# A change to a kernel

A Trainium2 kernel in raw Bass. Each change is traced through the code before it is run; then its result is given, and at the end why.

## The inputs

From the reference program:

~~~python
kernel_name = 'mk_gnn_preln_d2_gnn_r32_714f70'
~~~

The reference program's inputs, by name, type and shape:

~~~text
x: float32 [3125, 128]
src: int32 [53125]
dst: int32 [53125]
L0_gnn_W_in: float32 [128, 128]
L0_gnn_b_in: float32 [128]
L0_gnn_W1: float32 [128, 256]
L0_gnn_b1: float32 [256]
L0_gnn_W2: float32 [256, 128]
L0_gnn_b2: float32 [128]
L0_gnn_clearance: float32 [1]
L1_gnn_W1: float32 [128, 128]
L1_gnn_b1: float32 [128]
L1_gnn_W2: float32 [128, 128]
L1_gnn_b2: float32 [128]
~~~

## The kernel

This version passes the check below. Parts that the changes do not touch are left out, as marked.

~~~python
from contextlib import ExitStack
import concourse.bass as bass
from concourse import mybir
F32 = mybir.dt.float32
F16 = mybir.dt.float16
I32 = mybir.dt.int32
ALU = mybir.AluOpType
ACT = mybir.ActivationFunctionType
AX = mybir.AxisListType
NODES = 3125
P = 128
FULL = NODES // P
LAST = NODES - FULL * P
TILES = FULL + 1
SHORT = TILES - 1
STACK = 64
EDGES = 53125
FEAT = 128
HID = 256
STEPS = 12
DT = 0.5
EPS = 1e-5
GROUP_TILES = 4
GROUPS = [(0, 4), (4, 4), (8, 4), (12, 4), (16, 4), (21, 4), (20, 1)]
NG = len(GROUPS)
TAIL = NG - 1
SPANS = [(k0 * P, min(nt * P, NODES - k0 * P)) for k0, nt in GROUPS]
K_ORDER = [(k, g) for g, (k0, nt) in enumerate(GROUPS[:TAIL]) for k in range(k0, k0 + nt) if k != SHORT]
K_ORDER += [(SHORT, TAIL - 1), (GROUPS[TAIL][0], TAIL)]
WIN = 5
WINDOWS = NODES // WIN
WQ = 125
WCOLS = WINDOWS // WQ
WROW = TILES * WIN
SLOTS = 128
CHUNK = EDGES // WQ
BANK_WIN = 4
BANKS = 3
BATCH = BANKS * BANK_WIN
BATCHES = WINDOWS // BATCH
RUN = 2
EVERY = 4
TURN_AT = [2 + EVERY * g for g in range(NG)]
PROD_AT = [b + EVERY // 2 for b in TURN_AT]
LO_AT = [b + 4 for b in PROD_AT]
ENTRY_BATCHES = (LO_AT[-1] + 2) // 2 * 2
PACK = 4096
LANES = 32
BLOCK = NODES // 5
HALVES = [(0, 313), (313, BLOCK - 313)]
SUB = 5
TURNS = CHUNK // SUB
OPEN = 1
SCRATCH = TILES * FEAT + 512 + 128 + 1024 + 256 + 512
SPLIT_TOP = 14
LN_SCALE = 2.0**11
ROW_BOUND = 12.0
def gnn_kernel(nc, x, src, dst, W_in, b_in, W1, b1, W2, b2, clearance, G1, gb1, G2, gb2, out):
    ctx = ExitStack()
    with ctx:
        def sb(name, shape, dt):
            return ctx.enter_context(nc.sbuf_tensor(name, shape, dt))
        def sem(name):
            return ctx.enter_context(nc.semaphore(name))
        rdeg_dram = nc.dram_tensor("rdeg_scratch", (NODES,), F32).ap()
        dinv_dram = nc.dram_tensor("dinv_scratch", (NODES,), F32).ap()
        deg_dram = nc.dram_tensor("deg_scratch", (NODES,), F32).ap()
        packed_dram = nc.dram_tensor("packed_scratch", (EDGES,), I32).ap()
        x2_dram = nc.dram_tensor("x2_scratch", (NODES, FEAT), F32).ap()
        rest_dram = nc.dram_tensor("rest_scratch", (TILES, P, NODES), F16).ap()
        adj_flat = sb("adj", [P, TILES * NODES + 1], F16)
        adj = adj_flat[:, 0:TILES * NODES].rearrange("p (k d) -> p k d", k=TILES)
        state = sb("state", [P, TILES, FEAT], F32)
        hi = sb("hi", [P, TILES, FEAT], F16)
        lo = sb("lo", [P, TILES, FEAT], F16)
        w_in = sb("w_in", [FEAT, FEAT], F32)
        w1 = sb("w1", [FEAT, HID], F32)
        w2 = sb("w2", [FEAT, 2, FEAT], F32)
        wg = sb("wg", [FEAT, 2, FEAT], F32)
        bias = sb("bias", [P, 4, FEAT], F32)
# ... lines 81 to 86 left out
        at = [0]
        def col(n):
            at[0] += n
            return cols[:, at[0] - n:at[0]]
# ... lines 91 to 99 left out
        scale = col(STEPS + 1)
# ... lines 101 to 105 left out
        ln_a = col(TILES)
        ln_b = col(TILES)
# ... lines 108 to 121 left out
        hid = [scratch[:, o:o + 1024].rearrange("p (h n) -> p h n", h=2),
               scratch[:, o + 1024:o + 1280].rearrange("p (h n) -> p h n", h=2)]
# ... lines 124 to 171 left out
        def place(n, like=room):
            o[0] += n
            return like[:, o[0] - n:o[0]]
# ... lines 175 to 177 left out
        first = place(1)
# ... lines 179 to 200 left out
        ps = ctx.enter_context(nc.psum_tensor("ps", [128, 8, 512], F32))
        ps_agg = [ps[:, 0, :], ps[:, 1, :], ps[:, 2, :]]
        ps_hid = [ps[:, 3, :], ps[:, 4, :]]
        ps_out = [ps[:, 5, :], ps[:, 6, :]]
        s_x = [sem(f"x_loaded{g}") for g in range(NG)]
        s_w = sem("weights_loaded")
        s_dst = sem("destinations_loaded")
# ... lines 208 to 247 left out
        s_now = sem("step_scales_ready")
        s_hi = sem("hi_ready")
        s_lo = sem("lo_ready")
        s_agg = sem("sums_over_edges_ready")
        s_aggT = sem("means_ready")
        s_hid = sem("hidden_products_ready")
        s_gelu = sem("gelu_ready")
# ... lines 255 to 275 left out
        s_fac = sem("x2_factors_ready")
        s_x2o = [sem(f"x2_stored{g}") for g in range(NG)]
        s_x2i = [sem(f"x2_reloaded{g}") for g in range(NG)]
        s_dinv = [sem(f"dinv_row_loaded{g}") for g in range(NG)]
        s_t = sem("norm_rows_ready")
        s_z = sem("second_layer_rows_ready")
        c_hi = [sem(f"gcn{n}_hi_ready") for n in range(2)]
        c_lo = [sem(f"gcn{n}_split_ready") for n in range(2)]
        c_agg = [sem(f"gcn{n}_sums_ready") for n in range(2)]
# ... lines 285 to 290 left out
        s_diag = sem("loops_added")
# ... lines 292 to 296 left out
        def rows(t, dram, g):
            k0, nt = GROUPS[g]
            k1 = min(k0 + nt, FULL)
            pairs = [(t[:, k0:k1, :], dram[k0 * P:k1 * P, :].rearrange("(k p) f -> p k f", p=P))]
            if k0 + nt == TILES:
                pairs.append((t[0:LAST, SHORT, :], dram[FULL * P:NODES, :]))
            return pairs
        def parts(g):
            return 2 if sum(GROUPS[g]) == TILES else 1
        def tiles_of(t, g):
            k0, nt = GROUPS[g]
            return t[:, k0:k0 + nt, :].rearrange("p k f -> p (k f)")
        def window_layout(a):
            return a.rearrange("(g q d) -> q g d", g=WCOLS, q=WQ)
# ... lines 311 to 426 left out
                def stream_rest(turn, g):
                    c0, n = SPANS[g]
                    with pool.Fori(0, TILES) as k:
                        pool.wait_ge(s_restu, (turn * NG + g) * TILES + k + OPEN)
                        pool.dma_start(rest_tile[:, 0:n],
                                       rest_dram[bass.ds(k, 1), :, c0:c0 + n].rearrange("k p d -> p (k d)")
                                       ).then_inc(s_rest[g], 16)
# ... lines 434 to 437 left out
        def _(pe):
# ... lines 439 to 454 left out
            def degree_total():
                pe.wait_ge(s_deg, 1)
                nc.tensor.matmul(ps[0:1, 6, 64:65], deg_sum[0:WQ, :], ones_col[0:WQ, :], start=True, stop=True
                                 ).then_inc(s_degsum, 1)
            def entry_transpose(g):
                k0, nt = GROUPS[g]
                pe.wait_ge(s_y, g + 1)
                if g == 0:
                    pe.wait_ge(s_flag, 1)
                else:
                    pe.wait_ge(s_yTc, g)
                for i in range(nt):
                    mm = nc.tensor.transpose(ps[:, 6, i * P:(i + 1) * P], state[:, k0 + i, :], ident[:, :])
                mm.then_inc(s_yT, 1)
            def entry_product(g):
                k0, nt = GROUPS[g]
                pe.wait_ge(s_b_in, 32)
                pe.wait_ge(s_yTc, g + 1)
                if g >= 1:
                    pe.wait_ge(s_upd, g)
                nc.tensor.matmul(ps[:, 7, 0:nt * FEAT], ones_row, bias[0:1, 0:1, :].broadcast_to((1, nt, FEAT)),
                                 start=True, stop=False)
                for i in range(nt):
                    mm = nc.tensor.matmul(ps[:, 7, i * FEAT:(i + 1) * FEAT], yT[g % 2][:, i, :], w_in[:, :],
                                          start=False, stop=(i == nt - 1))
                mm.then_inc(s_e, 1)
            def window(buf, w, bank, place):
                b, i_ = w // RUN, w % RUN
                target = bank[:, 0:BANK_WIN * WROW].rearrange("p (k c) -> p k c", k=TILES)
                return nc.tensor.matmul(target[:, :, place * WIN:(place + 1) * WIN], Lb[buf][:, b, :, i_],
                                        Rb[buf][:, b, :, i_].rearrange("p (k d) -> p k d", d=WIN),
                                        start=True, stop=True)
            def multiply(u, i):
                pe.wait_ge(s_lr[u], i + 1)
                pe.wait_ge(s_ev[u], i + OPEN)
                for w in range(BATCH):
                    mm = window(u, w, ps[:, 3 * u + w // BANK_WIN, :], w % BANK_WIN)
                mm.then_inc(s_mm[u], 1)
# ... lines 493 to 503 left out
            pe.wait_ge(s_last[0], 1)
            window(0, 0, ps[:, 6, :], 0).then_inc(s_last[1], 1)
            missed = pe.value_load(flag[0:1, 0:1], min_val=0, max_val=1)
            with pe.If(missed != 0):
                pe.wait_ge(s_last[2], 1)
                pe.wait_ge(g_conv, 1)
                def tile_sum(j, number, left):
                    first = (j * (TILES + 1) + number) * TURNS
                    pe.wait_ge(g_ready, first + 1)
                    for b, (c0, n) in enumerate(HALVES):
                        nc.tensor.matmul(ps[:, b, 0:n], g_zero, c625[:, c0:c0 + n], start=True, stop=False)
                    with pe.Fori(0, TURNS) as c:
                        pe.wait_ge(g_ready, first + c + 1)
                        for s in range(SUB):
                            for b, (c0, n) in enumerate(HALVES):
                                mm = nc.tensor.matmul(ps[:, b, 0:n], left(s), gR[:, s, c0:c0 + n],
                                                      start=False, stop=False)
                        mm.then_inc(g_done, 1)
                    for b, (c0, n) in enumerate(HALVES):
                        mm = nc.tensor.matmul(ps[:, b, 0:n], g_zero, c625[:, c0:c0 + n], start=False, stop=True)
                    mm.then_inc(g_tile, 1)
                with pe.Fori(0, 5) as j:
                    with pe.Fori(0, TILES) as k:
# ... lines 527 to 529 left out
                    pe.wait_ge(g_kept, j * TILES + TILES + OPEN)
                    tile_sum(j, TILES, lambda s: g_one)
                pe.wait_ge(g_degk, 5 + OPEN)
            def edge_sums(turn, g, split, first):
                c0, n = SPANS[g]
                bank = ps_agg[2 if g == TAIL else g % 2][:, 0:n]
                for at, (k, owner) in enumerate(K_ORDER):
                    if g == 0:
                        pe.wait_ge(split, first + owner + 1)
                        if k == SHORT:
                            pe.wait_ge(s_pair, 16)
                    if k == K_ORDER[-1][0]:
                        with pe.If(missed != 0):
                            with pe.Fori(0, TILES) as r:
                                pe.wait_ge(s_rest[g], (turn * TILES + r + 1) * 16)
                                nc.tensor.matmul(bank, hi[:, bass.ds(r, 1), :].rearrange("p k f -> p (k f)"),
                                                 rest_tile[:, 0:n], start=False, stop=False)
                                nc.tensor.matmul(bank, lo[:, bass.ds(r, 1), :].rearrange("p k f -> p (k f)"),
                                                 rest_tile[:, 0:n], start=False, stop=False).then_inc(s_restu, 1)
                    nc.tensor.matmul(bank, hi[:, k, :], adj[:, k, c0:c0 + n], start=(at == 0), stop=False)
                    if k != SHORT:
                        mm = nc.tensor.matmul(bank, lo[:, k, :], adj[:, k, c0:c0 + n], start=False,
                                              stop=(k == K_ORDER[-1][0]))
                return mm
            pe.wait_ge(s_last[2], 1)
            pe.wait_ge(s_w, 16 * 8)
            def step(t):
                def hidden(g):
                    n = SPANS[g][1]
                    pe.wait_ge(s_aggT, t * NG + g + 1 + OPEN)
                    pe.wait_ge(s_gelu, t * 2 * NG + 2 * g + OPEN)
                    for h in range(2):
                        nc.tensor.matmul(ps_hid[h][:, 0:n], w1[:, h * FEAT:(h + 1) * FEAT],
                                         agg[g == TAIL][:, 0:n], start=True, stop=True).then_inc(s_hid, 1)
                def outputs(g):
                    nt = GROUPS[g][1]
                    pe.wait_ge(s_gelu, t * 2 * NG + 2 * g + 2 + OPEN)
                    pe.wait_ge(s_tanh, t * NG + (g if g < TAIL else 0) + OPEN)
                    for i in range(nt):
                        for h in range(2):
                            mm = nc.tensor.matmul(ps_out[g == TAIL][:, i * FEAT:(i + 1) * FEAT],
                                                  hid[g == TAIL][:, h, i * P:(i + 1) * P], w2[:, h, :],
                                                  start=(h == 0), stop=(h == 1))
                    mm.then_inc(s_out, 1)
                for g in range(NG):
                    pe.wait_ge(s_aggT, t * NG + max(g - 1, 0) + OPEN)
                    edge_sums(t, g, s_lo, t * NG).then_inc(s_agg, 1)
                    if g >= 2:
                        outputs(g - 2)
                    if g >= 1:
                        hidden(g - 1)
                hidden(TAIL)
                outputs(TAIL - 1)
                outputs(TAIL)
            with pe.Fori(0, STEPS - 1) as t:
                step(t)
            step(STEPS - 1)
            for layer in range(2):
                def product(g):
                    nt = GROUPS[g][1]
                    pe.wait_ge(c_aggT[layer], g + 1)
                    if 0 < g < TAIL:
                        pe.wait_ge(c_use[layer], g)
                    for i in range(nt):
                        mm = nc.tensor.matmul(ps_out[g == TAIL][:, i * FEAT:(i + 1) * FEAT],
                                              agg[g == TAIL][:, i * P:(i + 1) * P], wg[:, layer, :],
                                              start=True, stop=True)
                    mm.then_inc(c_out[layer], 1)
                for g in range(NG):
                    if 2 <= g < TAIL:
                        pe.wait_ge(c_aggT[layer], g - 1)
                    if layer == 0:
                        pe.wait_ge(s_diag, g + 1)
                    edge_sums(STEPS + layer, g, c_lo[layer], 0).then_inc(c_agg[layer], 1)
                    if g >= 1:
                        product(g - 1)
                    if layer == 0 and g == 3:
                        pe.wait_ge(s_sq, 1)
                        nc.tensor.matmul(ps[:, 7, 0:1], ones_all, top[:, 0:1], start=True, stop=True).then_inc(s_sqT, 1)
                product(TAIL)
        @block.scalar
        def _(act):
            def split_hi(group, state_count, factor):
                act.wait_ge(s_upd, state_count)
                nc.scalar.activation(tiles_of(hi, group), tiles_of(state, group), ACT.Copy, scale=factor
                                     ).then_inc(s_hi, 1)
            for done in (*s_ev, s_gelu, s_tanh):
                act.sem_inc(done, OPEN)
            with nc.allow_non_contiguous_dma("one float on every partition"):
                act.dma_start(decay, clearance.rearrange("(a f) -> a f", a=1).broadcast_to((128, 1))).then_inc(s_decay, 16)
            act.dma_start(w_in[:, :], W_in).then_inc(s_b_in, 16)
            act.dma_start(bias[0:1, 0, :], b_in.rearrange("(a f) -> a f", a=1)).then_inc(s_b_in, 16)
            act.wait_ge(s_packed_out, 32)
            act.dma_start(w1[:, :], W1).then_inc(s_w, 16)
            act.dma_start(w2[:, :, :], W2.rearrange("(h p) f -> p h f", p=FEAT)).then_inc(s_w, 16)
            act.dma_start(wg[:, 0, :], G1).then_inc(s_w, 16)
# ... lines 626 to 631 left out
            def slot_edges(g):
                act.wait_ge(s_keysT, g + 1)
                nc.scalar.activation(edge_i[:, g * WQ:(g + 1) * WQ], ps[:, g, 0:WQ], ACT.Relu).then_inc(s_edge, 1)
            def slot_keys(g):
                act.wait_ge(s_bits, g + 1)
                q = slice(g * WQ, (g + 1) * WQ)
                nc.scalar.activation(key_l[:, q], row_i[:, q], ACT.Copy)
                nc.scalar.activation(key_r[:, q], lane_i[:, q], ACT.Copy).then_inc(s_kc, 1)
# ... lines 640 to 646 left out
            def entry_copy(g):
                nt = GROUPS[g][1]
                act.wait_ge(s_yT, g + 1)
                if g >= 2:
                    act.wait_ge(s_e, g - 1)
                nc.scalar.activation(yT[g % 2][:, 0:nt, :], ps[:, 6, 0:nt * P].rearrange("p (k f) -> p k f", f=P),
                                     ACT.Relu).then_inc(s_yTc, 1)
            def entry_tanh(g):
                act.wait_ge(s_e, g + 1)
                nc.scalar.activation(tiles_of(state, g), ps[:, 7, 0:GROUPS[g][1] * FEAT], ACT.Tanh).then_inc(s_upd, 1)
            def evict(u, i):
                act.wait_ge(s_mm[u], i + 1 + OPEN)
                nc.scalar.activation(
                    adj[:, :, bass.ds((i * 2 + u) * BATCH * WIN, BATCH * WIN)].rearrange(
                        "p k (b c) -> p b k c", b=BANKS),
                    ps[:, 3 * u:3 * u + 3, 0:BANK_WIN * WROW].rearrange(
                        "p b (k c) -> p b k c", k=TILES), ACT.Copy).then_inc(s_ev[u], 1)
            for b in range(ENTRY_BATCHES):
                evict(b % 2, b // 2)
# ... lines 666 to 674 left out
            nc.scalar.activation(
                adj[:, :, NODES - WIN:NODES],
                ps[:, 6, 0:BANK_WIN * WROW].rearrange("p (k c) -> p k c", k=TILES)[:, :, 0:WIN],
                ACT.Copy).then_inc(s_last[2], 1)
            act.wait_ge(s_deg1, 1)
            nc.scalar.activation(root[0:WQ, :], root[0:WQ, :], ACT.Sqrt).then_inc(s_sqrt, 1)
            def step(t, last):
                def gelu(g):
                    n = SPANS[g][1]
                    act.wait_ge(s_out, t * NG + (g if g < TAIL else 0) + OPEN)
                    for h in range(2):
                        act.wait_ge(s_hid, t * 2 * NG + 2 * g + h + 1 + OPEN)
                        nc.scalar.activation(hid[g == TAIL][:, h, 0:n], ps_hid[h][:, 0:n], ACT.Gelu,
                                             bias=b1c[:, h:h + 1], scale=now_unscale
                                             ).then_inc(s_gelu, 1)
                def tanh(g):
                    n = GROUPS[g][1] * FEAT
                    act.wait_ge(s_bias, t * NG + g + 1)
                    act.wait_ge(s_upd, (t + 1) * NG + g)
                    nc.scalar.activation(act_out[:, 0:n], ps_out[g == TAIL][:, 0:n], ACT.Tanh
                                         ).then_inc(s_tanh, 1)
                def next_hi(g):
                    split_hi(g, (t + 1) * NG + g + 1, next_scale[:, :])
                def norm_rows(g, batch_):
                    k0, nt = GROUPS[g]
                    act.wait_ge(s_fac, batch_)
                    act.wait_ge(s_x2o[g], 16 * parts(g))
                    for k in range(k0, k0 + nt):
                        last_ = nc.scalar.activation(state[:, k, :], state[:, k, :], ACT.Relu,
                                                     bias=ln_b[:, k:k + 1], scale=ln_a[:, k:k + 1])
                    last_.then_inc(s_t, 1)
                def norm_hi(g):
                    act.wait_ge(s_t, g + 1)
                    nc.scalar.activation(tiles_of(hi, g), tiles_of(state, g), ACT.Copy).then_inc(c_hi[0], 1)
                act.wait_ge(s_now, t + 1)
                for g in range(1, NG):
                    if last and g == TAIL:
                        norm_rows(3, 2)
                        act.wait_ge(s_agg, (t + 1) * NG)
                        norm_hi(0)
                    if g >= 2:
                        tanh(g - 2)
                    gelu(g - 1)
                    if last and g == 4:
                        for b in range(3):
                            norm_rows(b, 1)
                if last:
                    norm_hi(1)
                    gelu(TAIL)
                    norm_hi(2)
                    tanh(TAIL - 1)
                    norm_hi(3)
                    tanh(TAIL)
                    for g in range(4, NG):
                        norm_rows(g, 3)
                        norm_hi(g)
                else:
                    gelu(TAIL)
                    act.wait_ge(s_agg, (t + 1) * NG)
                    for g in range(3):
                        next_hi(g)
                    tanh(TAIL - 1)
                    for g in range(3, TAIL - 1):
                        next_hi(g)
                    tanh(TAIL)
                    for g in range(TAIL - 1, NG):
                        next_hi(g)
# ... lines 742 to 744 left out
            act.wait_ge(s_top, 1)
            act.wait_ge(c_agg[0], NG)
            for g in range(NG):
                act.wait_ge(s_z, g + 1)
                nc.scalar.activation(tiles_of(hi, g), tiles_of(state, g), ACT.Copy, scale=top[:, 2:3]
                                     ).then_inc(c_hi[1], 1)
        @block.vector
        def _(dve):
            chain = [0]
            def link(ins):
                chain[0] += 1
                ins.then_inc(s_v, 1)
                dve.wait_ge(s_v, chain[0])
            V = nc.vector
# ... lines 759 to 789 left out
            def power_of_two(dst_, inverse, src_):
                link(V.tensor_scalar(dst_.bitcast(I32), src_.bitcast(I32), 0x7F800000, None, ALU.bitwise_and))
                link(V.tensor_scalar(inverse.bitcast(I32), dst_.bitcast(I32), -1.0, float(254 << 23),
                                     ALU.mult, ALU.add))
# ... lines 794 to 798 left out
            def row_statistics(g):
                k0, nt = GROUPS[g]
                for k in range(k0, k0 + nt):
                    last_ = V.bn_stats(stats[:, k, :], state[:, k, :])
                return last_
            def variances():
                for k in range(TILES):
                    last_ = V.bn_aggr(mv[:, k, :], stats[:, k, :])
                link(last_)
                return V.tensor_scalar(ln_b[:, :], mv[:, :, 1], EPS, None, ALU.add)
            def key_group(g):
                dve.wait_ge(s_wedges[g], 16)
                V.tensor_scalar(wedge[:, g, :], wedge_i[:, g, :], wbase[:, g:g + 1], float(LANES * 1023), ALU.subtract,
                                ALU.min).then_inc(s_keys, 1)
            def key_fields(g):
                dve.wait_ge(s_edge, g + 1)
                q = slice(g * WQ, (g + 1) * WQ)
                V.tensor_scalar(row_i[:, q], edge_i[:, q], P - 1, None, ALU.bitwise_and)
                V.tensor_scalar(lane_i[:, q], edge_i[:, q], 7, None, ALU.arith_shift_right).then_inc(s_bits, 1)
            for g in range(NG):
                dve.wait_ge(s_x[g], 16 * parts(g))
                last = row_statistics(g)
                if g >= 2:
# ... lines 822 to 826 left out
            def degree_steps():
                dve.wait_ge(s_kc, WCOLS)
                for d in range(WIN + 1):
                    last_ = V.tensor_scalar(steps16[:, d, :], key_r, float(LANES * d + 1), None, ALU.is_ge)
                last_.then_inc(s_steps, 1)
            def degrees():
                dve.wait_ge(s_counted, 1)
                sums = ps[0:WQ, 6, 0:WCOLS * (WIN + 1)].rearrange("p (g d) -> p g d", d=WIN + 1)
                link(V.tensor_copy(root[0:WQ, :].rearrange("p (g d) -> p g d", d=WIN), sums[:, :, 1:WIN + 1]))
                link(V.tensor_tensor(deg[0:WQ, :].rearrange("p (g d) -> p g d", d=WIN), sums[:, :, 0:WIN],
                                     root[0:WQ, :].rearrange("p (g d) -> p g d", d=WIN), ALU.subtract))
                V.tensor_reduce(deg_sum[0:WQ, :], deg[0:WQ, :], AX.X, ALU.add).then_inc(s_deg, 1)
            def norm_factors():
                dve.wait_ge(s_std, 1)
                link(V.reciprocal(ln_a[:, :], ln_a[:, :]))
                V.scalar_tensor_tensor(out=ln_b[:, :], in0=mv[:, :, 0], scalar=-1.0, in1=ln_a[:, :], op0=ALU.mult,
                                       op1=ALU.mult).then_inc(s_ln, 1)
            def lo_of(group, values, factor):
                k0, nt = GROUPS[group]
                k1 = min(k0 + nt, FULL)
                if k1 < k0 + nt:
                    V.scalar_tensor_tensor(out=hi[STACK:P, SHORT, :], in0=values[0:STACK, SHORT, :],
                                           scalar=factor[0:STACK, :] if factor is not None else 1.0,
                                           in1=hi[0:STACK, SHORT, :], op0=ALU.mult, op1=ALU.subtract)
                return V.scalar_tensor_tensor(out=lo[:, k0:k1, :], in0=values[:, k0:k1, :],
                                              scalar=factor if factor is not None else 1.0,
                                              in1=hi[:, k0:k1, :], op0=ALU.mult, op1=ALU.subtract)
            def split_lo(group, hi_count, factor):
                dve.wait_ge(s_hi, hi_count)
                lo_of(group, state, factor).then_inc(s_lo, 1)
            def bias_of(row_, nt):
                return bias[:, row_:row_ + 1, :].broadcast_to((P, nt, FEAT))
            def one_hots(u, first_window, nw):
                b, w = max(nw // RUN, 1), min(nw, RUN)
                for buf, keys, counts in ((Lb[u], key_l, count_l), (Rb[u], key_r, count_r)):
                    m = buf.shape[2]
                    k_ = keys[:, bass.ds(first_window, nw)].rearrange("p (b o w) -> p b o w", o=1, w=w)
                    c_ = counts[:, :, 0:w].rearrange("p (o i) w -> p o i w", o=1)
                    last_ = V.tensor_tensor(buf[:, 0:b, :, 0:w], c_.broadcast_to((128, b, m, w)),
                                            k_.broadcast_to((128, b, m, w)), ALU.is_equal)
                return last_
            def batch(u, i):
                dve.wait_ge(s_mm[u], i + OPEN)
                one_hots(u, (i * 2 + u) * BATCH, BATCH).then_inc(s_lr[u], 1)
# ... lines 871 to 900 left out
                def turns(j, number, with_left):
                    first_turn = (j * (TILES + 1) + number) * TURNS
                    with dve.Fori(0, TURNS) as c:
                        dve.wait_ge(g_conv, j * per_block + number + 2)
                        dve.wait_ge(g_done, first_turn + c + OPEN)
                        for s in range(SUB):
                            at_ = bass.ds(c * SUB + s, 1)
                            if with_left:
                                V.tensor_scalar(gL[:, s, :], c625[:, 0:128], e_sk[:, at_], None, ALU.is_equal)
                            last_ = V.tensor_scalar(gR[:, s, :], c625, e_dst[:, at_], None, ALU.is_equal)
                        last_.then_inc(g_ready, 1)
                    dve.wait_ge(g_tile, j * (TILES + 1) + number + 1)
# ... lines 913 to 944 left out
            def step(t, last):
                def means(g):
                    c0, n_ = SPANS[g]
                    dve.wait_ge(s_agg, t * NG + g + 1)
                    dve.wait_ge(s_hid, t * 2 * NG + (2 * g if g < TAIL else 0) + OPEN)
                    V.tensor_tensor(agg[g == TAIL][:, 0:n_], ps_agg[2 if g == TAIL else g % 2][:, 0:n_],
                                    row[:, c0:c0 + n_], ALU.mult).then_inc(s_aggT, 1)
                def add_bias(g):
                    nt = GROUPS[g][1]
                    dve.wait_ge(s_out, t * NG + g + 1 + OPEN)
                    p_ = ps_out[g == TAIL][:, 0:nt * FEAT].rearrange("p (k f) -> p k f", f=FEAT)
                    V.tensor_tensor(p_, p_, bias_of(1, nt), ALU.add).then_inc(s_bias, 1)
                def update(g):
                    n_ = GROUPS[g][1] * FEAT
                    dve.wait_ge(s_tanh, t * NG + g + 1 + OPEN)
                    V.scalar_tensor_tensor(out=tiles_of(state, g), in0=tiles_of(state, g), scalar=now_keep,
                                           in1=act_out[:, 0:n_], op0=ALU.mult, op1=ALU.add).then_inc(s_upd, 1)
                def next_lo(g):
                    split_lo(g, (t + 1) * NG + g + 1, next_scale[:, :])
                dve.wait_ge(s_hi, (t + 1) * NG)
                dve.wait_ge(s_lo, (t + 1) * NG)
                V.tensor_scalar(now_unscale, unscale[:, bass.ds(t, 1)], 1.0, None, ALU.mult)
                V.tensor_scalar(next_scale, scale[:, bass.ds(t + 1, 1)], 1.0, None, ALU.mult).then_inc(s_now, 1)
                if last:
                    last_step(means, add_bias, update)
                    return
                for g in range(TAIL):
                    if g >= 2:
                        add_bias(g - 2)
                        update(g - 2)
                    means(g)
                means(TAIL)
                add_bias(TAIL - 2)
                update(TAIL - 2)
                dve.wait_ge(s_now, t + 1)
                for g in range(3):
                    next_lo(g)
                add_bias(TAIL - 1)
                update(TAIL - 1)
                for g in range(3, TAIL - 1):
                    next_lo(g)
                add_bias(TAIL)
                update(TAIL)
                next_lo(TAIL - 1)
                dve.wait_ge(s_hi, (t + 2) * NG)
                V.tensor_copy(now_keep, keep)
                next_lo(TAIL)
            span = NODES + P
            def add_loops(g):
                k0, nt = GROUPS[g]
                k1 = min(k0 + nt, FULL)
                diag = adj_flat[:, k0 * span:k1 * span].rearrange("p (k r) -> p k r", r=span)[:, :, 0:P]
                last_ = V.tensor_tensor(diag, diag, ident[:, :].rearrange("p (o d) -> p o d", o=1).broadcast_to((P, k1 - k0, P)),
                                        ALU.add)
                if k1 < k0 + nt:
                    for p0 in (0, STACK):
                        corner = adj_flat[p0:p0 + LAST, FULL * span:FULL * span + LAST]
                        last_ = V.tensor_tensor(corner, corner, ident[p0:p0 + LAST, p0:p0 + LAST], ALU.add)
                last_.then_inc(s_diag, 1)
            def add_input(g):
                k0, nt = GROUPS[g]
                k1 = min(k0 + nt, FULL)
                dve.wait_ge(s_upd, STEPS * NG + g + 1)
                dve.wait_ge(s_xr[g], 16 * parts(g))
                if k1 < k0 + nt:
                    V.scalar_tensor_tensor(out=state[0:LAST, SHORT, :], in0=state[0:LAST, SHORT, :], scalar=DT,
                                           in1=xload[0:LAST, SHORT, :], op0=ALU.mult, op1=ALU.add)
                V.scalar_tensor_tensor(out=state[:, k0:k1, :], in0=state[:, k0:k1, :], scalar=DT,
                                       in1=xload[:, k0:k1, :], op0=ALU.mult, op1=ALU.add).then_inc(s_x2, 1)
                dve.wait_ge(s_x2, g + 1)
                for i in range(nt):
                    last_ = V.bn_stats(stats2[:, g % 3 * 4 + i, :], state[:, k0 + i, :])
                link(last_)
                for i in range(nt):
                    last_ = V.bn_aggr(mv[:, k0 + i, :], stats2[:, g % 3 * 4 + i, :])
                last_.then_inc(s_x2a, 1)
                dve.wait_ge(s_x2a, g + 1)
            def row_factors(k0, k1):
                k_ = slice(k0, k1)
                a_, b_, t_ = ln_a[:, k_], ln_b[:, k_], guess[:, k_]
                link(V.tensor_scalar(b_, mv[:, k_, 1], EPS, None, ALU.add))
                link(V.tensor_scalar(t_.bitcast(I32), b_.bitcast(I32), 1, None, ALU.arith_shift_right))
                link(V.tensor_scalar(a_.bitcast(I32), t_.bitcast(I32), -1.0, float(0x5F3759DF), ALU.mult, ALU.add))
                for _ in range(3):
                    link(V.tensor_tensor(t_, a_, a_, ALU.mult))
                    link(V.scalar_tensor_tensor(out=t_, in0=t_, scalar=-0.5, in1=b_, op0=ALU.mult, op1=ALU.mult))
                    link(V.scalar_tensor_tensor(out=a_, in0=t_, scalar=1.5, in1=a_, op0=ALU.add, op1=ALU.mult))
                link(V.scalar_tensor_tensor(out=a_, in0=a_, scalar=LN_SCALE, in1=dinv_col[:, k_], op0=ALU.mult,
                                            op1=ALU.mult))
                V.scalar_tensor_tensor(out=b_, in0=mv[:, k_, 0], scalar=-1.0, in1=a_, op0=ALU.mult, op1=ALU.mult
                                       ).then_inc(s_fac, 1)
            def norm_lo(g):
                dve.wait_ge(c_hi[0], g + 1)
                lo_of(g, state, None).then_inc(c_lo[0], 1)
            def last_step(means, add_bias, update):
                for g in range(TAIL):
                    if g >= 2:
                        add_bias(g - 2)
                        update(g - 2)
                    means(g)
                    add_loops(g)
                    if g >= 2:
                        add_input(g - 2)
                    if g == 4:
                        row_factors(0, 12)
                    if g == 5:
                        row_factors(12, 16)
                means(TAIL)
                add_loops(TAIL)
                add_bias(TAIL - 2)
                update(TAIL - 2)
                norm_lo(0)
                add_input(TAIL - 2)
                add_bias(TAIL - 1)
                update(TAIL - 1)
                norm_lo(1)
                norm_lo(2)
                add_input(TAIL - 1)
                add_bias(TAIL)
                update(TAIL)
                add_input(TAIL)
                row_factors(16, TILES)
                for g in range(3, NG):
                    norm_lo(g)
            with dve.Fori(0, STEPS - 1) as t:
                step(t, False)
            step(STEPS - 1, True)
            for layer in range(2):
                def scaled(g):
                    c0, n_ = SPANS[g]
                    dve.wait_ge(c_agg[layer], g + 1)
                    if layer == 0:
                        dve.wait_ge(s_dinv[g], 16)
                    if 0 < g < TAIL:
                        dve.wait_ge(c_out[layer], g)
                    V.tensor_tensor(agg[g == TAIL][:, 0:n_], ps_agg[2 if g == TAIL else g % 2][:, 0:n_],
                                    row[:, c0:c0 + n_], ALU.mult).then_inc(c_aggT[layer], 1)
                def rows_out(g):
                    k0, nt = GROUPS[g]
                    n_ = nt * FEAT
                    dve.wait_ge(c_out[layer], g + 1)
                    p_ = ps_out[g == TAIL][:, 0:n_].rearrange("p (k f) -> p k f", f=FEAT)
                    a_ = act_out[:, 0:n_].rearrange("p (k f) -> p k f", f=FEAT)
# ... lines 1088 to 1090 left out
                    if layer == 0:
# ... lines 1092 to 1094 left out
                        V.scalar_tensor_tensor(out=state[:, k0:k0 + nt, :], in0=a_, scalar=0.0, in1=d_,
                                               op0=ALU.max, op1=ALU.mult).then_inc(s_z, 1)
                        dve.wait_ge(s_z, g + 1)
                    else:
# ... lines 1099 to 1103 left out
                def next_layer_lo(g):
                    dve.wait_ge(c_hi[1], g + 1)
                    lo_of(g, state, top[:, 2:3]).then_inc(c_lo[1], 1)
# ... lines 1107 to 1139 left out
_INS = ["x", "src", "dst", "L0_gnn_W_in", "L0_gnn_b_in", "L0_gnn_W1", "L0_gnn_b1", "L0_gnn_W2", "L0_gnn_b2",
        "L0_gnn_clearance", "L1_gnn_W1", "L1_gnn_b1", "L1_gnn_W2", "L1_gnn_b2"]
_OUTS = [((NODES, FEAT), "float32")]
def kernel(**inputs):
# ... lines 1144 to 1149 left out
    for name in _INS:
        a = _np.ascontiguousarray(inputs[name])
        arrays[f"in_{name}_dram"] = a
        args.append(nc.dram_tensor(f"in_{name}_dram", a.shape, _mybir.dt.from_np(a.dtype), kind="ExternalInput").ap())
    for i, (shape, dtype) in enumerate(_OUTS):
        dt = _mybir.dt.from_np(_np.dtype(dtype))
        args.append(nc.dram_tensor(f"out_{i}_dram", shape, dt, kind="ExternalOutput").ap())
# ... lines 1157 to 1161 left out
~~~

## The check

Each version is built for the chip and then run in the instruction-level simulator with its race detector on. The run must end, and the outputs must be finite and agree with the reference within bounds. A version can fail by a data race, a semaphore race, a deadlock, NaN or inf, wrong values, a read of memory that it has not written, or a refusal by the build. The simulator fills memory that was never written with NaN and refuses most reads of bytes that still belong to an earlier tile.

## Change 1, to the kernel above

~~~diff
--- before.py
+++ after.py
@@ -27,6 +27,8 @@
 SPANS = [(k0 * P, min(nt * P, NODES - k0 * P)) for k0, nt in GROUPS]
 K_ORDER = [(k, g) for g, (k0, nt) in enumerate(GROUPS[:TAIL]) for k in range(k0, k0 + nt) if k != SHORT]
 K_ORDER += [(SHORT, TAIL - 1), (GROUPS[TAIL][0], TAIL)]
+HEAD = 2 * GROUP_TILES
+LAST_HEAD = GROUP_TILES
 WIN = 5
 WINDOWS = NODES // WIN
 WQ = 125
@@ -201,6 +203,7 @@
         ps = ctx.enter_context(nc.psum_tensor("ps", [128, 8, 512], F32))
         ps_agg = [ps[:, 0, :], ps[:, 1, :], ps[:, 2, :]]
         ps_hid = [ps[:, 3, :], ps[:, 4, :]]
+        ps_hid_tail = [ps[:, 7, 0:P], ps[:, 7, P:2 * P]]
         ps_out = [ps[:, 5, :], ps[:, 6, :]]
         s_x = [sem(f"x_loaded{g}") for g in range(NG)]
         s_w = sem("weights_loaded")
@@ -530,12 +533,25 @@
                     pe.wait_ge(g_kept, j * TILES + TILES + OPEN)
                     tile_sum(j, TILES, lambda s: g_one)
                 pe.wait_ge(g_degk, 5 + OPEN)
-            def edge_sums(turn, g, split, first):
+            def edge_sums(turn, g, split, first, part=(0, TILES)):
                 c0, n = SPANS[g]
                 bank = ps_agg[2 if g == TAIL else g % 2][:, 0:n]
-                for at, (k, owner) in enumerate(K_ORDER):
+                his, los = split
+                def product(values, k, is_first, is_last):
+                    return nc.tensor.matmul(bank, values[:, k, :], adj[:, k, c0:c0 + n], start=is_first, stop=is_last)
+                for at in range(*part):
+                    k, owner = K_ORDER[at]
+                    if g == 0 and owner == 0:
+                        if at == 0:
+                            pe.wait_ge(his, first + 1)
+                            for i in range(GROUP_TILES):
+                                product(hi, K_ORDER[i][0], i == 0, False)
+                            pe.wait_ge(los, first + 1)
+                            for i in range(GROUP_TILES):
+                                mm = product(lo, K_ORDER[i][0], False, False)
+                        continue
                     if g == 0:
-                        pe.wait_ge(split, first + owner + 1)
+                        pe.wait_ge(los, first + owner + 1)
                         if k == SHORT:
                             pe.wait_ge(s_pair, 16)
                     if k == K_ORDER[-1][0]:
@@ -546,20 +562,19 @@
                                                  rest_tile[:, 0:n], start=False, stop=False)
                                 nc.tensor.matmul(bank, lo[:, bass.ds(r, 1), :].rearrange("p k f -> p (k f)"),
                                                  rest_tile[:, 0:n], start=False, stop=False).then_inc(s_restu, 1)
-                    nc.tensor.matmul(bank, hi[:, k, :], adj[:, k, c0:c0 + n], start=(at == 0), stop=False)
+                    product(hi, k, at == 0, False)
                     if k != SHORT:
-                        mm = nc.tensor.matmul(bank, lo[:, k, :], adj[:, k, c0:c0 + n], start=False,
-                                              stop=(k == K_ORDER[-1][0]))
+                        mm = product(lo, k, False, k == K_ORDER[-1][0])
                 return mm
             pe.wait_ge(s_last[2], 1)
             pe.wait_ge(s_w, 16 * 8)
-            def step(t):
+            def step(t, last):
                 def hidden(g):
                     n = SPANS[g][1]
                     pe.wait_ge(s_aggT, t * NG + g + 1 + OPEN)
-                    pe.wait_ge(s_gelu, t * 2 * NG + 2 * g + OPEN)
+                    pe.wait_ge(s_gelu, t * 2 * NG + (2 * g if g < TAIL else 0) + OPEN)
                     for h in range(2):
-                        nc.tensor.matmul(ps_hid[h][:, 0:n], w1[:, h * FEAT:(h + 1) * FEAT],
+                        nc.tensor.matmul(ps_hid_tail[h] if g == TAIL else ps_hid[h][:, 0:n], w1[:, h * FEAT:(h + 1) * FEAT],
                                          agg[g == TAIL][:, 0:n], start=True, stop=True).then_inc(s_hid, 1)
                 def outputs(g):
                     nt = GROUPS[g][1]
@@ -572,18 +587,28 @@
                                                   start=(h == 0), stop=(h == 1))
                     mm.then_inc(s_out, 1)
                 for g in range(NG):
-                    pe.wait_ge(s_aggT, t * NG + max(g - 1, 0) + OPEN)
-                    edge_sums(t, g, s_lo, t * NG).then_inc(s_agg, 1)
+                    if g == 0:
+                        edge_sums(t, 0, (s_hi, s_lo), t * NG, (HEAD, TILES)).then_inc(s_agg, 1)
+                    else:
+                        pe.wait_ge(s_aggT, t * NG + g - 1 + OPEN)
+                        edge_sums(t, g, (s_hi, s_lo), t * NG).then_inc(s_agg, 1)
                     if g >= 2:
                         outputs(g - 2)
                     if g >= 1:
                         hidden(g - 1)
                 hidden(TAIL)
+                pe.wait_ge(s_aggT, t * NG + TAIL - 1 + OPEN)
+                if last:
+                    pe.wait_ge(s_diag, 1)
+                    edge_sums(STEPS, 0, (c_hi[0], c_lo[0]), 0, (0, LAST_HEAD))
+                else:
+                    edge_sums(t + 1, 0, (s_hi, s_lo), (t + 1) * NG, (0, HEAD))
                 outputs(TAIL - 1)
                 outputs(TAIL)
+            edge_sums(0, 0, (s_hi, s_lo), 0, (0, HEAD))
             with pe.Fori(0, STEPS - 1) as t:
-                step(t)
-            step(STEPS - 1)
+                step(t, False)
+            step(STEPS - 1, True)
             for layer in range(2):
                 def product(g):
                     nt = GROUPS[g][1]
@@ -600,7 +625,8 @@
                         pe.wait_ge(c_aggT[layer], g - 1)
                     if layer == 0:
                         pe.wait_ge(s_diag, g + 1)
-                    edge_sums(STEPS + layer, g, c_lo[layer], 0).then_inc(c_agg[layer], 1)
+                    edge_sums(STEPS + layer, g, (c_hi[layer], c_lo[layer]), 0,
+                              (LAST_HEAD if layer == 0 and g == 0 else 0, TILES)).then_inc(c_agg[layer], 1)
                     if g >= 1:
                         product(g - 1)
                     if layer == 0 and g == 3:
@@ -683,8 +709,9 @@
                     n = SPANS[g][1]
                     act.wait_ge(s_out, t * NG + (g if g < TAIL else 0) + OPEN)
                     for h in range(2):
-                        act.wait_ge(s_hid, t * 2 * NG + 2 * g + h + 1 + OPEN)
-                        nc.scalar.activation(hid[g == TAIL][:, h, 0:n], ps_hid[h][:, 0:n], ACT.Gelu,
+                        act.wait_ge(s_hid, t * 2 * NG + 2 * g + (2 if g == TAIL else h + 1) + OPEN)
+                        nc.scalar.activation(hid[g == TAIL][:, h, 0:n],
+                                             ps_hid_tail[h] if g == TAIL else ps_hid[h][:, 0:n], ACT.Gelu,
                                              bias=b1c[:, h:h + 1], scale=now_unscale
                                              ).then_inc(s_gelu, 1)
                 def tanh(g):
@@ -695,47 +722,35 @@
                                          ).then_inc(s_tanh, 1)
                 def next_hi(g):
                     split_hi(g, (t + 1) * NG + g + 1, next_scale[:, :])
-                def norm_rows(g, batch_):
-                    k0, nt = GROUPS[g]
-                    act.wait_ge(s_fac, batch_)
-                    act.wait_ge(s_x2o[g], 16 * parts(g))
-                    for k in range(k0, k0 + nt):
-                        last_ = nc.scalar.activation(state[:, k, :], state[:, k, :], ACT.Relu,
-                                                     bias=ln_b[:, k:k + 1], scale=ln_a[:, k:k + 1])
-                    last_.then_inc(s_t, 1)
                 def norm_hi(g):
                     act.wait_ge(s_t, g + 1)
-                    nc.scalar.activation(tiles_of(hi, g), tiles_of(state, g), ACT.Copy).then_inc(c_hi[0], 1)
+                    nc.scalar.activation(tiles_of(hi, g), tiles_of(state, g), ACT.Relu).then_inc(c_hi[0], 1)
                 act.wait_ge(s_now, t + 1)
-                for g in range(1, NG):
-                    if last and g == TAIL:
-                        norm_rows(3, 2)
-                        act.wait_ge(s_agg, (t + 1) * NG)
-                        norm_hi(0)
+                for g in range(1, TAIL):
                     if g >= 2:
                         tanh(g - 2)
                     gelu(g - 1)
-                    if last and g == 4:
-                        for b in range(3):
-                            norm_rows(b, 1)
+                act.wait_ge(s_agg, (t + 1) * NG)
                 if last:
-                    norm_hi(1)
+                    for g in range(3):
+                        norm_hi(g)
+                    tanh(TAIL - 2)
+                    gelu(TAIL - 1)
                     gelu(TAIL)
-                    norm_hi(2)
+                    norm_hi(3)
                     tanh(TAIL - 1)
-                    norm_hi(3)
+                    norm_hi(4)
                     tanh(TAIL)
-                    for g in range(4, NG):
-                        norm_rows(g, 3)
-                        norm_hi(g)
+                    norm_hi(5)
+                    norm_hi(6)
                 else:
+                    for g in range(4):
+                        next_hi(g)
+                    tanh(TAIL - 2)
+                    gelu(TAIL - 1)
                     gelu(TAIL)
-                    act.wait_ge(s_agg, (t + 1) * NG)
-                    for g in range(3):
-                        next_hi(g)
+                    next_hi(4)
                     tanh(TAIL - 1)
-                    for g in range(3, TAIL - 1):
-                        next_hi(g)
                     tanh(TAIL)
                     for g in range(TAIL - 1, NG):
                         next_hi(g)
@@ -844,13 +859,14 @@
             def lo_of(group, values, factor):
                 k0, nt = GROUPS[group]
                 k1 = min(k0 + nt, FULL)
+                op = ALU.max if factor is None else ALU.mult
                 if k1 < k0 + nt:
                     V.scalar_tensor_tensor(out=hi[STACK:P, SHORT, :], in0=values[0:STACK, SHORT, :],
-                                           scalar=factor[0:STACK, :] if factor is not None else 1.0,
-                                           in1=hi[0:STACK, SHORT, :], op0=ALU.mult, op1=ALU.subtract)
+                                           scalar=0.0 if factor is None else factor[0:STACK, :],
+                                           in1=hi[0:STACK, SHORT, :], op0=op, op1=ALU.subtract)
                 return V.scalar_tensor_tensor(out=lo[:, k0:k1, :], in0=values[:, k0:k1, :],
-                                              scalar=factor if factor is not None else 1.0,
-                                              in1=hi[:, k0:k1, :], op0=ALU.mult, op1=ALU.subtract)
+                                              scalar=0.0 if factor is None else factor,
+                                              in1=hi[:, k0:k1, :], op0=op, op1=ALU.subtract)
             def split_lo(group, hi_count, factor):
                 dve.wait_ge(s_hi, hi_count)
                 lo_of(group, state, factor).then_inc(s_lo, 1)
@@ -974,15 +990,15 @@
                         update(g - 2)
                     means(g)
                 means(TAIL)
+                dve.wait_ge(s_now, t + 1)
+                next_lo(0)
                 add_bias(TAIL - 2)
+                next_lo(1)
                 update(TAIL - 2)
-                dve.wait_ge(s_now, t + 1)
-                for g in range(3):
+                for g in range(2, 5):
                     next_lo(g)
                 add_bias(TAIL - 1)
                 update(TAIL - 1)
-                for g in range(3, TAIL - 1):
-                    next_lo(g)
                 add_bias(TAIL)
                 update(TAIL)
                 next_lo(TAIL - 1)
@@ -1033,7 +1049,16 @@
                                             op1=ALU.mult))
                 V.scalar_tensor_tensor(out=b_, in0=mv[:, k_, 0], scalar=-1.0, in1=a_, op0=ALU.mult, op1=ALU.mult
                                        ).then_inc(s_fac, 1)
+            def norm_rows(g):
+                k0, nt = GROUPS[g]
+                dve.wait_ge(s_fac, 1 if g < 3 else 2 if g < 5 else 3)
+                dve.wait_ge(s_x2o[g], 16 * parts(g))
+                for k in range(k0, k0 + nt):
+                    last_ = V.tensor_scalar(state[:, k, :], state[:, k, :], ln_a[:, k:k + 1], ln_b[:, k:k + 1],
+                                            ALU.mult, ALU.add)
+                last_.then_inc(s_t, 1)
             def norm_lo(g):
+                dve.wait_ge(s_t, g + 1)
                 dve.wait_ge(c_hi[0], g + 1)
                 lo_of(g, state, None).then_inc(c_lo[0], 1)
             def last_step(means, add_bias, update):
@@ -1047,25 +1072,32 @@
                         add_input(g - 2)
                     if g == 4:
                         row_factors(0, 12)
-                    if g == 5:
-                        row_factors(12, 16)
+                        for b in range(3):
+                            norm_rows(b)
                 means(TAIL)
-                add_loops(TAIL)
+                norm_lo(0)
                 add_bias(TAIL - 2)
+                norm_lo(1)
                 update(TAIL - 2)
-                norm_lo(0)
                 add_input(TAIL - 2)
+                row_factors(12, 20)
+                norm_rows(3)
                 add_bias(TAIL - 1)
+                norm_lo(2)
+                norm_rows(4)
                 update(TAIL - 1)
-                norm_lo(1)
-                norm_lo(2)
+                norm_lo(3)
                 add_input(TAIL - 1)
+                norm_lo(4)
                 add_bias(TAIL)
                 update(TAIL)
                 add_input(TAIL)
-                row_factors(16, TILES)
-                for g in range(3, NG):
-                    norm_lo(g)
+                row_factors(20, TILES)
+                norm_rows(5)
+                norm_rows(6)
+                add_loops(TAIL)
+                norm_lo(5)
+                norm_lo(6)
             with dve.Fori(0, STEPS - 1) as t:
                 step(t, False)
             step(STEPS - 1, True)
~~~

### Trace

1. Hunks in order.
 - Constants HEAD = 8 and LAST_HEAD = 4.
 - `ps_hid_tail`: two 128-column halves of bank 7.
 - `edge_sums`: takes a (his, los) pair and a `part`; owner-0 tiles of group 0 run four hi products, then four lo products.
 - `hidden`: TAIL writes bank 7 and waits on an earlier s_gelu value.
 - PE `step`: the first 8 tiles of the next step's group 0 run before `outputs(TAIL - 1)`, in bank 0; the last step runs 4 tiles of layer 0.
 - Layer loop: layer 0, group 0 resumes at index 4.
 - `gelu`: TAIL waits for both halves.
 - ACT order changed; `norm_rows` leaves ACT; `norm_hi` becomes Relu.
 - `lo_of`: max with 0.0 when there is no factor.
 - DVE order changed; `norm_rows` is now on DVE; row_factors ranges are 12, 20, 25; `add_loops(TAIL)` moves late.

2. K_ORDER partition. Tiles 0..19, then 21, 22, 23 make 23; (24, owner 5) and (20, owner 6) make 25 = TILES. Indices 0..3 are owner 0 and 4..7 owner 1. Part (0, 8) runs four hi products, four lo products, then tiles 4..7; part (8, 25) starts at owner 2. Part (0, 4) runs only the owner-0 block; part (4, 25) starts at owner 1. `start` is true only for i == 0, and at == 0 is never reached elsewhere for group 0. `stop` and the rest products sit in the last index, so every product is issued once.

3. Is bank 0 free when the early head writes it? In step t its users are groups 0, 2, 4. Before the head PE waits `s_aggT, t * NG + TAIL - 1 + OPEN`, which means that means(0..4) are done. means(5) reads bank 1 and means(6) bank 2. Between head and remainder PE writes only banks 5 and 6, so no `start=True` clears bank 0's bits; the Trainium skill's PSUM page limits that clear to the bank written. In the last step layer 0 continues in bank 0 directly. For the head before the loop, bank 0 was read by ACT evictions preceding `s_last[2]`, which PE awaits.

4. Are hi and lo written before the head reads them? PE waits s_hi >= (t+1)*7+1, then s_lo >= (t+1)*7+1, then +2. ACT's next_hi order is 0,1,2,3,4,5,6; DVE's next_lo order is 0,1,(2,3,4),5,6, so counts name the right group. Overwriting is held by `act.wait_ge(s_agg, (t + 1) * NG)`, which follows every edge product of step t. next_lo(g) waits for s_hi behind that. The head's reads of group 0 precede step t+1's s_agg counts, so they are covered too.

5. Bank 7. hidden(TAIL) waits s_gelu >= t*14+1, all gelus of the previous step, including its reader of bank 7. At t = 0 entry_tanh's reads are behind s_upd = 7, which the s_lo = 7 wait in group 0 implies. Could PE write half 1 while ACT reads half 0? Both halves share the bank, which would collide; `2 if g == TAIL` makes ACT wait for both. The second start clears bits, not data. The later `ps[:, 7, 0:1]` product comes after outputs(TAIL), which waited for gelu(TAIL). n for TAIL is 128, matching the half.

6. Cycle in an ordinary step? After its loop DVE has update(0..3) and means(0..5). means(6) needs edge_sums(6), which needs only means(4). ACT has finished gelu(4), then next_hi(0..3) needs update(0..3): present. next_lo(0) passes. add_bias(4) needs outputs(4), issued at PE's g = 6 with gelu(4) and tanh(3) done. next_lo(1) passes; the PE head can finish. tanh(4) needs add_bias(4). gelu(5) and gelu(6) need hidden(5), hidden(6), issued before the head. next_hi(4) needs update(4), which needs tanh(4). next_lo(2..4) pass. outputs(5) needs gelu(5) and tanh(4). add_bias(5), tanh(5), update(5), then group 6, then next_hi(5), next_hi(6). No cycle, and trip t = 10 hands its head to step 11 with s_hi >= 78.

7. Last step. At g = 4 DVE has add_input(0..2), so mv 0..11 exist; row_factors gives s_fac 1; norm_rows(0..2) wait s_x2o. At g = 5 add_bias(3) needs outputs(3): PE is not held by norm_rows. ACT norm_hi(0..2) needs s_t 3 and s_agg: both arrive. norm_lo(0), add_bias(4), norm_lo(1), update(4) follow tanh(4). add_input(4) gives mv to 19; row_factors(12, 20) gives s_fac 2 for groups 3 and 4. norm_hi(3) needs s_t 4: norm_rows(3) comes before add_bias(5), which tanh(5) needs. norm_lo(3) needs norm_hi(3). norm_hi(4) follows tanh(5), and s_t 5 comes before update(5). norm_lo(4) follows. Groups 5 and 6 (tiles 21..24 and 20) take s_fac 3 after add_input(6). s_t, c_hi and c_lo all rise in order 0..6.

8. Could the DMA that raises s_x2o wait on something behind DVE? The stores' issuing lines are left out. What they need visibly, s_x2 for groups 0..2, is raised before norm_rows. An ACT norm_rows formerly paused there too, though DVE could then still run on; an unseen ordering remains a residual risk.

9. State hazards in norm_rows. It reads what add_input wrote on the same engine. The Trainium skill's VectorE page warns that the pipeline flush does not make a same-engine read safe; `dve.wait_ge(s_x2, g + 1)` and the s_fac wait close both data and scalars. Writing state over the store's source is closed by s_x2o. norm_lo reads state after `s_t`. The two pointer scalars are F32 columns, same dtype, starting at partition 0; legal.

10. Values. state is now un-rectified: hi = Relu(state), lo = max(state, 0) - hi, which equals the former split. Printed rows_out overwrites state for layer 0; part of it is left out. For SHORT both inputs start at partition 0 and the output at 64, as required for the stacked residue. The layer-1 and step paths pass a factor, so they keep mult.

11. add_loops(TAIL) late. It writes tile 20, columns 2560..2687, read only by group 6, which waits s_diag 7. The last-step head reads columns 0..511 of tiles 0..3; `pe.wait_ge(s_diag, 1)` covers their diagonals, and old readers ended before means(0).

12. Other reuse. act_out: tanh(g) waits s_upd for g earlier updates. hid: gelu(5) waits outputs(4). ps_out: outputs(5) waits tanh(4). now_unscale is rewritten only after update(6), past all gelus. The rest-tile stream keeps its turn and group order, since heads do not touch it.

13. Weighing: no fault follows from the printed lines. The riskiest new access is the early accumulation into bank 0, closed by the s_aggT wait for means(4) together with the s_hi and s_lo waits. The forecast is a pass, with the unseen DMA queue order as the main doubt.

Verdict before the run: it passes the check (chance of passing: 86 in 100).

### Result

The version passed the check. It also gave the right result on a Trainium2 chip.

## Why change 1 passed

A near version failed with a data race:

~~~text
PsumBankConflict: PSUM bank conflict (core 0): Activation READ(ps) and the earlier PE WRITE(ps) both use PSUM bank 7, partitions 0-31, and nothing orders them: the earlier instruction is PE instruction #1120 and engine Activation is only synchronized with PE instructions through #1119.
Prior Instruction I-1948 :  PE Matmult out=[dt.float32@ps_set+3712:[[4096, 128], [1, 128]]] in=[dt.float32@scratch_set+3712:[[5632, 128], [1, 128]], dt.float32@w1_set+128:[[256, 128], [1, 128]]] start_tensor_calc=True stop_tensor_calc=True tile_size=(128, 128) tile_position=(0, 0)  update:S[hidden_products_ready]++1
[cut]
~~~

From that version to this one:

~~~diff
--- before.py
+++ after.py
@@ -710,5 +710,5 @@
                     act.wait_ge(s_out, t * NG + (g if g < TAIL else 0) + OPEN)
                     for h in range(2):
-                        act.wait_ge(s_hid, t * 2 * NG + 2 * g + h + 1 + OPEN)
+                        act.wait_ge(s_hid, t * 2 * NG + 2 * g + (2 if g == TAIL else h + 1) + OPEN)
                         nc.scalar.activation(hid[g == TAIL][:, h, 0:n],
                                              ps_hid_tail[h] if g == TAIL else ps_hid[h][:, 0:n], ACT.Gelu,
~~~

The easiest place to break is PSUM bank 7. `ps_hid_tail = [ps[:, 7, 0:P], ps[:, 7, P:2 * P]]` puts both hidden halves of the last group into one bank, while the ordinary `ps_hid` halves have bank 3 and bank 4 each. A gelu that starts after only its own half may read bank 7 while PE still writes the other half. The columns differ, but the bank and the partitions are the same.

The near version waited for `2 * g + h + 1`. With g = 6 and h = 0 that is t*14 + 13 + OPEN, which the first half's matmul alone satisfies. The message shows the consequence. Its PE write starts at ps_set+3712 = 7*512 + 128, the second half, with w1_set+128, and is instruction #1120; Activation is synchronized only through #1119. The message prints the reading side only as an Activation read of bank 7; it is the gelu of half 0, since the edited term changes the wait only for g == TAIL and h = 0.

The changed term `(2 if g == TAIL else h + 1)` makes the wait t*14 + 14 + OPEN for both halves, so both matmuls finish before either read. The deciding rule is in the message (same bank and partitions, unordered) and in the Trainium skill's PSUM page, which forbids such overlap per bank and quadrant, even at disjoint columns. The chip result is reported separately from the simulator's.

The trace in hindsight. The forecast was right. Step 5 decided it: it asked whether PE could write half 1 while ACT reads half 0, and closed that with `2 if g == TAIL`, exactly the line the near version lacks. One sentence of step 7 is false as worded: of `norm_lo(0)`, `add_bias(4)`, `norm_lo(1)` and `update(4)`, only `update(4)` has to follow tanh(4), and tanh(4) itself waits for `add_bias(4)`, as step 6 says; the forecast does not depend on it. Step 8 left open what the stores behind s_x2o wait for, since those lines are left out; the pass settles that no deadlock arises there. Step 9's "F32 columns" rests on the left-out declaration of `cols`, and step 10 on a partly left-out `rows_out`; the passing values and build agree with both. Step 5's account of bank 7 before the first trip leans on initial splits that are not printed; no conflict was reported there.

To carry over. When two matmul outputs that had separate PSUM banks are moved into one bank, on the same partitions, check that the first reader waits for the last writer of that bank, not just for the writer of its own columns, or that the later matmul waits for that reader.
